# A change to a kernel

A Trainium2 kernel in Tile for eight cores. Each change is traced through the code before it is run; then its result is given, and at the end why.

## The inputs

From the reference program:

~~~python
kernel_name = 'mk_seq_postln_d1_jaxref_r8_38d937'
~~~

The reference program's inputs, by name, type and shape, before any split over the cores:

~~~text
L0_attn_u: bfloat16 [4, 1024, 128]
L0_attn_W_in: bfloat16 [256, 128]
L0_attn_log_lambda: bfloat16 [256]
L0_attn_W_out: bfloat16 [128, 256]
L0_attn_D: bfloat16 [128]
L0_ffn_ln1_w: bfloat16 [128]
L0_ffn_ln2_w: bfloat16 [128]
L0_ffn_Wq: bfloat16 [128, 128]
L0_ffn_bq: bfloat16 [128]
L0_ffn_Wk: bfloat16 [128, 32]
L0_ffn_bk: bfloat16 [32]
L0_ffn_Wv: bfloat16 [128, 32]
L0_ffn_bv: bfloat16 [32]
L0_ffn_qn_w: bfloat16 [8]
L0_ffn_kn_w: bfloat16 [8]
L0_ffn_Wg: bfloat16 [8, 8]
L0_ffn_bg: bfloat16 [8]
L0_ffn_Wo: bfloat16 [128, 128]
L0_ffn_bo: bfloat16 [128]
L0_ffn_Wr: bfloat16 [128, 8]
L0_ffn_br: bfloat16 [8]
L0_ffn_W1: bfloat16 [8, 128, 512]
L0_ffn_b1: bfloat16 [8, 512]
L0_ffn_W2: bfloat16 [8, 256, 128]
L0_ffn_b2: bfloat16 [8, 128]
~~~

## The kernel

This version passes the check below.

~~~python
import numpy as np
import ml_dtypes
import concourse.bass as bass
from concourse import mybir
BF = mybir.dt.bfloat16
F32 = mybir.dt.float32
I32 = mybir.dt.int32
ACTF = mybir.ActivationFunctionType
ALU = mybir.AluOpType
P = 128
NEG = -1.0e30
FILL = 368
LIM = 60.0
LIM_BITS = int(np.float32((LIM / 8.0 ** 0.5) ** 0.5).view(np.int32))
def input_shard_spec():
    return {"L0_attn_u": (("core_a", "core_b"), None, None)}
def _tables():
    inv_freq = 1.0 / 10000.0 ** (np.arange(0, 8, 2, dtype=np.float64) / 8.0)
    rope = np.zeros((2, P, 4, 2, 3, 8), np.float32)
    p = np.arange(P)
    for par in range(2):
        for c in range(4):
            toks = [256 * c + 2 * p + par]
            for b in range(2):
                toks.append(128 * (2 * c + b) + 2 * (p % 64) + np.where(p < 64, par, 1 - par))
            for h in range(3):
                f = toks[h][:, None] * inv_freq[None, :]
                rope[par, :, c, 0, h, :] = np.concatenate([np.cos(f), np.cos(f)], 1)
                rope[par, :, c, 1, h, :] = np.concatenate([-np.sin(f), np.sin(f)], 1)
    causal = np.zeros((2, P, P), np.float32)
    for par in range(2):
        keys = 2 * (p % 64) + np.where(p < 64, par, 1 - par)
        causal[par] = np.where(keys[None, :] <= 2 * (p[:, None] % 64) + par, 0.0, NEG)
    bdmask = (p[:, None] // 8 == p[None, :] // 8).astype(np.float32)
    rep = (np.arange(8)[:, None] == p[None, :] % 8).astype(np.float32)
    keep = np.where(causal[:, 0:64] == 0.0, 3.0e38, 0.0).transpose(0, 2, 1)
    return rope, causal, keep, bdmask, rep
def kernel(tc, ins, outs):
    nc = tc.nc
    bf = ml_dtypes.bfloat16
    rope_np, causal_np, keep_np, bd_np, rep_np = _tables()
    rk_np = np.concatenate([rope_np.reshape(2, P, 192), causal_np, keep_np], 2)
    rope_d = nc.inline_tensor(rk_np.astype(bf), "rope_c")
    bd_d = nc.inline_tensor(bd_np.astype(bf), "bd_c")
    rep_d = nc.inline_tensor(rep_np.astype(bf), "rep_c")
    u, W_in, ll, W_out, D = (ins["L0_attn_" + n] for n in ("u", "W_in", "log_lambda", "W_out", "D"))
    (ln1_w, ln2_w, Wq, bq, Wk, bk, Wv, bv, qn_w, kn_w, Wg, bg, Wo, bo, Wr, br, W1, b1, W2, b2) = (
        ins["L0_ffn_" + n]
        for n in "ln1_w ln2_w Wq bq Wk bk Wv bv qn_w kn_w Wg bg Wo bo Wr br W1 b1 W2 b2".split()
    )
    out = outs[0]
    E_ = mybir.EngineType
    V, S, G, T = nc.vector, nc.scalar, nc.gpsimd, nc.tensor
    def col(ap):
        return ap[:].unsqueeze(1)
    def row(ap, n=P):
        return ap[:].partition_broadcast(n)
    with (
        tc.sbuf_pool(name="const", bufs=1) as cp,
        tc.sbuf_pool(name="work", bufs=2) as wp,
        tc.sbuf_pool(name="pt", bufs=4) as pp,
        tc.psum_pool(name="ps_s", bufs=2) as ps_s,
        tc.psum_pool(name="ps_a", bufs=1) as ps_a,
        tc.psum_pool(name="ps_m", bufs=3) as ps_m,
    ):
        def mm(o, l, r, start=True, stop=True, **k):
            return T.matmul(o, l, r, start=start, stop=stop, skip_group_check=True, **k)
        def psm(shape, dt=F32):
            return ps_m.tile(shape, dt, name="psm", tag="psm")
        def ct(shape, dt, name):
            return cp.tile(shape, dt, name=name)
        u_nat = ct([P, 8, P], BF, "u_nat")
        uv = u[0].rearrange("(b p) d -> p b d", p=P)
        win_nat = ct([P, 2, P], BF, "win_nat")
        wout_nat = ct([P, P, 2], BF, "wout_nat")
        llt = ct([P, 2], BF, "llt")
        Dt = ct([P, 1], BF, "Dt")
        l1 = ct([P, 2], BF, "l1")
        wqkv_n = ct([P, 192], BF, "wqkv_n")
        bqkv = ct([P, 192], BF, "bqkv")
        wqk = ct([P, 2, 8], BF, "wqk")
        rk = ct([P, 384], BF, "rk")
        sm8 = ct([8, 12], BF, "sm8")
        eyeb = ct([P, P], BF, "eyeb")
        eye = ct([P, P], F32, "eye")
        onec = ct([P, 1], BF, "onec")
        epsc = ct([P, 3], F32, "epsc")
        qpd = ct([P, 4, 4, 128], BF, "qpd")
        kpd = ct([P, 8, 128], BF, "kpd")
        vaug = ct([P, 8, 4, 9], BF, "vaug")
        lam = ct([P, 2], F32, "lam")
        oml = ct([P, 2], F32, "oml")
        el = ct([P, 2], F32, "el")
        winT = ct([P, 256], BF, "winT")
        uT = ct([P, 4, 2, 64, 2], BF, "uT")
        xs = [ct([P, 4, 2, 64, 2], BF, f"xs{h}") for h in range(2)]
        KT = ct([P, 8, 4, P], BF, "KT")
        Q4 = ct([P, 4, 4, P], BF, "Q4")
        x1b = ct([P, 4, P], F32, "x1b")
        x1s = ct([P, 4, P], F32, "x1s")
        rope = ct([P, 4, 2, 24, 8], BF, "rope")
        w8 = ct([P, 8], F32, "w8")
        woc = ct([P, 2, P], BF, "woc")
        wot = ct([P, 2, P], F32, "wot")
        wom = ct([P, 2], F32, "wom")
        Df = ct([P, 2], F32, "Df")
        dc = ct([P, P], BF, "dc")
        l1f = ct([P, 2], F32, "l1f")
        wqkv = ct([P, 192], BF, "wqkv")
        rep = ct([8, P], BF, "rep")
        bdm = ct([P, P], BF, "bdm")
        bo_b = ct([P, P], BF, "bo_b")
        wo_n = ct([P, P], BF, "wo_n")
        wr_n = ct([P, 8], BF, "wr_n")
        br_b = ct([P, 8], BF, "br_b")
        w1 = ct([P, 8, 512], BF, "w1")
        w2 = ct([P, 8, 2, P], BF, "w2")
        b1p = ct([16, 512], BF, "b1p")
        b2p = ct([16, P], BF, "b2p")
        wmax = ct([1, 1], F32, "wmax")
        run = ct([P, 9], F32, "run")
        tri = ct([P, 2, P], F32, "tri")
        smax = ct([P, 4, 16], F32, "smax")
        wz = ct([P, 512], BF, "wz")
        wgr = ct([8, 16, 8], BF, "wgr")
        wgbd = ct([P, P], BF, "wgbd")
        bgn = ct([P, 1], F32, "bgn")
        wrf = ct([P, 8], F32, "wrf")
        gather = [ct([P, 8, P], BF, f"gather{c}") for c in range(4)]
        mine = [ct([P, P], BF, f"mine{c}") for c in range(4)]
        rkv = rk[:, 0:192].rearrange("p (c t h d) -> p c t h d", c=4, t=2, h=3)
        kpv = kpd[:].rearrange("p b (g r) -> p b g r", g=4)
        qpv = qpd[:].rearrange("p c j (g r) -> p c (j g) r", g=4)
        spar = nc.gpsimd.partition_id() % 2
        tpar = nc.tensor.partition_id() % 2
        tpar = nc.tensor.snap(tpar)
        toth = nc.tensor.snap(1 - tpar)
        def half(t, c, sel):
            return t[:, c, :, :, bass.ds(sel, 1)]
        def loads():
            D_ = nc.sync.dma_start
            D_(out=u_nat[:, 0:2, :], in_=uv[:, 0:2, :])
            nc.scalar.dma_start(out=wqk[:, 1, :], in_=row(kn_w))
            D_(out=wqk[:, 0, :], in_=row(qn_w))
            nc.scalar.dma_start(out=llt[:], in_=ll[:].rearrange("(p h) -> p h", h=2))
            D_(out=win_nat[:], in_=W_in[:, :].rearrange("(p h) d -> p h d", h=2))
            S.preload_act_table_set("natural_log_exp_and_others")
            D_(out=wout_nat[:], in_=W_out[:, :].rearrange("d (p h) -> d p h", h=2))
            nc.gpsimd.dma_start(
                out=rk[:], in_=rope_d[bass.ds(spar, 1), :, :].rearrange("o p a -> (o p) a"),
            )
            G.memset(qpd[:, 2:4], 0.0)
            D_(out=Dt[:], in_=col(D))
            D_(out=u_nat[:, 2:4, :], in_=uv[:, 2:4, :])
            D_(out=wqkv_n[:, 0:128], in_=Wq[:, :])
            D_(out=wqkv_n[:, 128:160], in_=Wk[:, :])
            D_(out=wqkv_n[:, 160:192], in_=Wv[:, :])
            D_(out=l1[:, 0:1], in_=col(ln1_w))
            D_(out=u_nat[:, 4:6, :], in_=uv[:, 4:6, :])
            D_(out=bqkv[:, 0:128], in_=row(bq))
            D_(out=bqkv[:, 128:160], in_=row(bk))
            D_(out=bqkv[:, 160:192], in_=row(bv))
            D_(out=u_nat[:, 6:8, :], in_=uv[:, 6:8, :])
            D_(out=sm8[:, 2:3], in_=col(bg))
            D_(out=sm8[:, 3:11], in_=Wg[:, :])
            D_(out=rep[:], in_=rep_d[:, :])
            D_(out=bdm[:], in_=bd_d[:, :])
            D_(out=l1[:, 1:2], in_=col(ln2_w))
            D_(out=bo_b[:], in_=row(bo))
            D_(out=wo_n[:], in_=Wo[:, :])
            D_(out=wr_n[:], in_=Wr[:, :])
            D_(out=br_b[:], in_=row(br))
            D_(out=w1[:], in_=W1[:, :, :].rearrange("e d f -> d e f"))
            D_(out=w2[:], in_=W2[:, :, :].rearrange("e (h f) d -> f e h d", h=2))
            D_(out=b1p[0:8, :], in_=b1[:, :])
            D_(out=b2p[8:16, :], in_=b2[:, :])
        def expand_rope(c):
            for t in range(2):
                wr_ = wp.tile([P, 1, 8], F32, name="wr_")
                G.tensor_tensor(wr_[:, 0, :], rkv[:, c, t, 0, :], w8[:], ALU.mult)
                G.tensor_copy(rope[:, c, t, 0:16, :], wr_[:].to_broadcast([P, 16, 8]))
            for t in range(2):
                G.tensor_copy(
                    rope[:, c, t, 16:24, :].rearrange("p (b g) d -> p b g d", b=2),
                    rkv[:, c, t, 1:3, :].unsqueeze(2).to_broadcast([P, 2, 4, 8]),
                )
        heads = {}
        def head_in(c):
            pt = psm([P, 1024], BF)
            for b in range(2):
                T.transpose(pt[:, 128 * b : 128 * b + 128], u_nat[:, 2 * c + b, :], eyeb[:])
            S.activation(uT[:, c].rearrange("p a b c -> p (a b c)"), pt[:, 0:256], ACTF.Copy)
        def head_proj(c):
            heads[c] = up = ps_s.tile([P, 2, 256], F32, name="hd", tag="sps")
            for h in range(2):
                mm(up[:, h, :], winT[:, 128 * h : 128 * h + 128], uT[:, c].rearrange("p a b c -> p (a b c)"))
        def head_out(c):
            up = cp.tile([P, 2, 256], F32, name=f"up{c}")
            S.activation(up[:], heads[c][:], ACTF.Copy)
            heads[c] = up
        def scan(c, h):
            up = heads[c]
            init = 0.0 if c == 0 else xs[h][:, c - 1, 1, 63, 1:2]
            V.tensor_tensor_scan(
                xs[h][:, c].rearrange("p a b c -> p (a b c)"),
                lam[:, h : h + 1].to_broadcast([P, 256]),
                up[:, h, :], init, ALU.mult, ALU.add,
            )
        def prep(c, lite=False):
            yield 0
            zc = psm([P, 512])
            zcv = zc[:, 0:256].rearrange("p (b s i) -> p b s i", b=2, s=2)
            sels = ((0, tpar), (1, toth))
            for s_, sel in sels:
                mm(zcv[:, :, s_, :], dc[:], half(uT, c, sel), start=(s_ == 0), stop=False)
                mm(zcv[:, :, s_, :], eyeb[:], half(uT, c, sel), start=False, stop=False)
            for h in range(2):
                for s_, sel in sels:
                    mm(zcv[:, :, s_, :], woc[:, h, :], half(xs[h], c, sel), start=False, stop=(h == 1))
            yield 1
            z32 = wp.tile([P, 2, 2, 64], F32, name="z32")
            zv = z32[:].rearrange("p a b c -> p (a b c)")
            if c < 2:
                S.activation(zv, zc[:, 0:256], ACTF.Copy)
            else:
                V.tensor_copy(zv, zc[:, 0:256])
            yield 0
            zof = wp.tile([P, 2, 64], F32, name="zof")
            zcb = wp.tile([P, 3, 2, 64], BF, name="zcb")
            zcv2 = zcb[:].rearrange("p k b i -> p k (b i)")
            zsq = wp.tile([P, 3, 2, 64], BF, name="zsq")
            zsv = zsq[:].rearrange("p k b i -> p k (b i)")
            V.tensor_copy(zcb[:, 0:2].rearrange("p k b i -> p (k b i)"), zv)
            if c < 2:
                S.activation(zsq[:, 0:2].rearrange("p k b i -> p (k b i)"), zv, ACTF.Square)
            else:
                V.tensor_tensor(zsq[:, 0:2].rearrange("p k b i -> p (k b i)"), zv, zv, ALU.mult)
            V.tensor_copy(zcb[:, 2], zcb[:, 0:2, 0, :])
            V.tensor_copy(zsq[:, 2], zsq[:, 0:2, 0, :])
            G.tensor_copy(zof[:], z32[:, :, 0, :])
            yield 1
            qk = zc
            st = zc[:, 256:259]
            zo = zc[:, 260:388]
            for b in range(2):
                mm(st[:, b : b + 1], zsv[:, b], onec[:])
            for b in range(2):
                o = qk[:, 128:256].rearrange("p (t b n) -> p b t n", t=2, b=2)[:, b]
                mm(o, zcv2[:, b], wqkv[:, 128:192].rearrange("p (t n) -> p t n", t=2))
            mm(qk[:, 0:128], zcv2[:, 2], wqkv[:, 0:128])
            mm(st[:, 2:3], zsv[:, 2], onec[:])
            if c >= 2 and not lite:
                T.transpose(zo, zof[:].rearrange("p b i -> p (b i)"), eye[:])
            yield 1
            vv = wp.tile([P, 4], F32, name="vv")
            S.activation(vv[:, 0:3], st, ACTF.Ln, scale=1.0 + 1e-6, bias=epsc[:, 0:1])
            av = wp.tile([P, 4], F32, name="av")
            S.activation(av[:, 0:3], vv[:, 0:3], ACTF.Exp, scale=-0.5)
            S.activation(vv[:, 3:4], st[:, 2:3], ACTF.Ln, bias=epsc[:, 1:2])
            S.activation(av[:, 3:4], vv[:, 3:4], ACTF.Exp, scale=-0.5)
            yield 1
            yield 2
            X = wp.tile([P, 192], BF, name="X")
            V.scalar_tensor_tensor(X[:, 0:128], qk[:, 0:128], av[:, 2:3], bqkv[:, 0:128], ALU.mult, ALU.add)
            for b in range(2):
                V.scalar_tensor_tensor(
                    X[:, 128 + 32 * b : 160 + 32 * b], qk[:, 128 + 32 * b : 160 + 32 * b], av[:, b : b + 1],
                    bqkv[:, 128:160], ALU.mult, ALU.add,
                )
            sq = wp.tile([P, 192], BF, name="sq")
            V.tensor_tensor(sq[:], X[:], X[:], ALU.mult)
            t1 = wp.tile([P, 192], BF, name="t1")
            V.tensor_tensor(t1[:], X[:], rope[:, c, 0].rearrange("p h d -> p (h d)"), ALU.mult)
            ss = wp.tile([P, 24], F32, name="ss")
            V.tensor_reduce(ss[:], sq[:].rearrange("p (h d) -> p h d", d=8), mybir.AxisListType.X, ALU.add)
            for b in range(2):
                V.scalar_tensor_tensor(
                    vaug[:, 2 * c + b, :, 0:8],
                    qk[:, 192 + 32 * b : 224 + 32 * b].rearrange("p (g d) -> p g d", d=8), av[:, b : b + 1],
                    bqkv[:, 160:192].rearrange("p (g d) -> p g d", d=8), ALU.mult, ALU.add,
                )
            yield 1
            if c < 2 and not lite:
                T.transpose(zo, zof[:].rearrange("p b i -> p (b i)"), eye[:])
            t2 = wp.tile([P, 192], BF, name="t2")
            t2v = t2[:].rearrange("p (h a d) -> p h a d", a=2, d=4)
            Xv = X[:].rearrange("p (h a d) -> p h a d", a=2, d=4)
            rv = rope[:, c, 1].rearrange("p h (a d) -> p h a d", a=2)
            for a in range(2):
                V.tensor_tensor(t2v[:, :, a, :], Xv[:, :, 1 - a, :], rv[:, :, a, :], ALU.mult)
            V.tensor_tensor(t1[:], t1[:], t2[:], ALU.add)
            yield 1
            yield 2
            S.activation(ss[:], ss[:], ACTF.Ln, scale=1.0 / 8, bias=epsc[:, 2:3])
            rr = wp.tile([P, 24], F32, name="rr")
            S.activation(rr[:], ss[:], ACTF.Exp, scale=-0.5)
            yield 1
            yield 2
            V.tensor_tensor(
                kpv[:, 2 * c : 2 * c + 2, :, 0:8],
                t1[:, 128:192].rearrange("p (b g d) -> p b g d", b=2, d=8),
                rr[:, 16:24].rearrange("p (b g) -> p b g", b=2).unsqueeze(3).to_broadcast([P, 2, 4, 8]),
                ALU.mult,
            )
            V.tensor_tensor(
                qpd[:, c].rearrange("p j (g r) -> p j g r", g=4)[:, :, :, 0:8],
                t1[:, 0:128].rearrange("p (g j d) -> p j g d", j=4, d=8),
                rr[:, 0:16].rearrange("p (g j) -> p j g", j=4).unsqueeze(3).to_broadcast([P, 4, 4, 8]),
                ALU.mult,
            )
            if c and not lite:
                V.tensor_scalar(x1s[:, c, :], zo, av[:, 3:4], None, ALU.mult)
            yield 1
            tk = psm([P, 1024], BF)
            if c == 0:
                tq = ps_s.tile([P, 2, 512], F32, name="tq", tag="sps")[:, 0, :].bitcast(BF)
            elif c == 1:
                tq = psm([P, 1024], BF)
            else:
                tq = tk[:, 256:768]
            for b in range(2):
                T.transpose(tk[:, 128 * b : 128 * b + 128], kpd[:, 2 * c + b, :], eyeb[:])
            for j in range(4):
                T.transpose(tq[:, 128 * j : 128 * j + 128], qpd[:, c, j, :], eyeb[:])
            yield 1
            def keys(g):
                r = slice(32 * g, 32 * g + 32)
                o, i = KT[r, 2 * c : 2 * c + 2, g, :], tk[r, 0:256].rearrange("p (b k) -> p b k", b=2)
                if c == 0 and g < 2:
                    S.activation(o, i, ACTF.Copy)
                else:
                    V.tensor_copy(o, i)
            keys(0)
            keys(1)
            if c == 1:
                S.activation(Q4[:, c].rearrange("p j q -> p (j q)"), tq[:, 0:512], ACTF.Copy)
            else:
                V.tensor_copy(Q4[:, c].rearrange("p j q -> p (j q)"), tq[:, 0:512])
            keys(2)
            keys(3)
            if c == 0 and not lite:
                V.tensor_scalar(x1s[:, c, :], zo, av[:, 3:4], None, ALU.mult)
            yield 1
        units = [(c, kb, gp) for c in range(4) for kb in range(2 * c + 2) for gp in range(2)]
        accs, prs, Os, spss = {}, {}, {}, {}
        busy = []
        def late(i):
            c, kb, gp = units[i]
            return kb >= 2 * c and (0 < c < 3)
        def score(i):
            c, kb, gp = units[i]
            q0 = 64 if kb == 2 * c + 1 else 0
            sps = spss[i] = ps_s.tile([P, 2, 4, P], F32, name="sps", tag="sps")
            for gi in range(2):
                mm(sps[:, gi, :, q0:128], KT[:, kb, 2 * gp + gi, :], Q4[:, c, :, q0:128], stop=kb < 2 * c or late(i))
                if kb >= 2 * c and not late(i):
                    mm(sps[:, gi, :, q0 : q0 + 64], rk[:, 192:320],
                       eyeb[:, 0:64].unsqueeze(1).to_broadcast([P, 4, 64]), start=False)
        def score_bound():
            V.tensor_reduce(wmax[:], wqk[0:1].rearrange("p a b -> p (a b)"), mybir.AxisListType.X, ALU.max,
                            apply_absolute_value=True)
        def big_scores():
            v = nc.values_load(wmax[:].bitcast(I32), engines=[E_.PE, E_.Activation, E_.DVE, E_.Pool])
            return v > LIM_BITS
        def row_max(c):
            for j in range(4):
                for b in range(c + 1):
                    t = ps_s.tile([P, 2, 4, P], F32, name="smx", tag="sps")
                    for k in range(2):
                        mm(t[:, k], Q4[:, c, j, :], KT[:, 2 * b + k, :, :])
                    if b == c:
                        V.tensor_tensor(t[:], t[:], tri[:].unsqueeze(2).to_broadcast([P, 2, 4, P]), ALU.add)
                    V.tensor_reduce(
                        smax[:, b, 4 * j : 4 * j + 4], t[:].rearrange("p b g k -> p g b k"), mybir.AxisListType.XY, ALU.max,
                    )
            V.tensor_reduce(
                qpv[:, c, :, 8], smax[:, 0 : c + 1, :].rearrange("p b h -> p h b"), mybir.AxisListType.X, ALU.max, negate=True,
            )
        def expo(i):
            c, kb, gp = units[i]
            q0 = 64 if kb == 2 * c + 1 else 0
            sps = spss.pop(i)
            pr = prs[i] = pp.tile([P, 2, 4, P], BF, name="pr")
            S.activation(
                pr[:].rearrange("p a j q -> p (a j) q")[:, :, q0:128],
                sps[:].rearrange("p a j q -> p (a j) q")[:, :, q0:128],
                ACTF.Exp,
            )
            if late(i):
                dq = pr[:].rearrange("p a j q -> p (a j) q")[:, :, q0 : q0 + 64]
                G.tensor_tensor(dq.bitcast(mybir.dt.int16), dq.bitcast(mybir.dt.int16),
                                rk[:, 320:384].bitcast(mybir.dt.int16).unsqueeze(1).to_broadcast([P, 8, 64]), ALU.min)
        def fill(c, k=1):
            for _ in range(k):
                mm(accs[c][:, 144 : 144 + FILL], eyeb[:], wz[:, 0:FILL], start=False, stop=False)
        def weigh(i):
            c, kb, gp = units[i]
            q0 = 64 if kb == 2 * c + 1 else 0
            pr = prs.pop(i)
            if c not in accs:
                accs[c] = ps_a.tile([P, 512], F32, name="acc", tag="acc")
            acc = accs[c][:, 0:144].rearrange("p (h d) -> p h d", d=9)
            last = kb == 2 * c + 1
            for gi in range(2):
                g = 2 * gp + gi
                for j in range(4):
                    mm(
                        acc[q0:128, 4 * g + j, :], pr[:, gi, j, q0:128], vaug[:, kb, g, :],
                        start=(kb == 0 and g == 0 and j == 0), stop=last,
                    )
            if busy:
                busy.clear()
            elif not (last and (gp == 1 or c == 3)):
                fill(c)
            if last and gp == 1:
                rden = wp.tile([P, 16], F32, name="rden")
                V.reciprocal(rden[:], acc[:, :, 8])
                O = Os[c] = wp.tile([P, 16, 8], BF, name="O")
                V.tensor_tensor(O[:], acc[:, :, 0:8], rden[:].unsqueeze(2).to_broadcast([P, 16, 8]), ALU.mult)
        def post(c):
            O = Os.pop(c)
            tail = c == 3
            def idle(k):
                if tail:
                    fill(3, k)
            pa = psm([P, 512])
            oT_ = pa[:, 0:64].bitcast(BF)
            T.transpose(oT_, O[:].rearrange("p h d -> p (h d)"), eyeb[:])
            G.tensor_tensor(x1b[:, c, :], x1s[:, c, :], bo_b[:], ALU.add)
            yield 1
            OT = wp.tile([P, P], BF, name="OT")
            V.tensor_copy(OT[:], oT_)
            yield 1
            gp_ = pa[:, 128:256]
            mm(gp_, wgbd[:], OT[:])
            xT = ps_s.tile([P, 512], F32, name="xT", tag="sps")[:, 0:128] if tail else pa[:, 0:128]
            if tail:
                mm(xT, x1b[:, c, :], eye[:], start=True, stop=False)
            idle(5)
            yield 1
            tg = wp.tile([P, P], F32, name="tg")
            S.activation(tg[:], gp_, ACTF.Exp, bias=bgn[:], scale=-1.0)
            yield 0 if tail else 1
            S.activation(tg[:], tg[:], ACTF.Ln, bias=1.0)
            yield 0
            S.activation(tg[:], tg[:], ACTF.Exp, scale=-1.0)
            yield 1
            if tail:
                yield 2
            og = wp.tile([P, P], BF, name="og")
            V.tensor_tensor(og[:], tg[:], OT[:], ALU.mult)
            yield 1
            if not tail:
                mm(xT, x1b[:, c, :], eye[:], start=True, stop=False)
            mm(xT, wo_n[:], og[:], start=False, stop=True)
            ao = pa[:, 256:384]
            mm(ao, og[:], wo_n[:])
            idle(2)
            yield 1
            xTf = wp.tile([P, P], F32, name="xTf")
            S.activation(xTf[:], xT, ACTF.Copy)
            x2 = wp.tile([P, P], F32, name="x2")
            V.tensor_tensor(x2[:], ao, x1b[:, c, :], ALU.add)
            junk = wp.tile([P, P], F32, name="junk")
            ms = wp.tile([P, 1], F32, name="ms")
            V.tensor_tensor_reduce(
                out=junk[:], in0=x2[:], in1=x2[:], op0=ALU.mult, op1=ALU.add, scale=1.0 / P, scalar=1e-6,
                accum_out=ms[:],
            )
            yield 1
            yield 2
            xTb = wp.tile([P, P], BF, name="xTb")
            V.tensor_scalar(xTb[:], xTf[:], l1f[:, 1:2], None, ALU.mult)
            lg = pa[:, 384:392]
            mm(lg, xTf[:], wrf[:])
            idle(5)
            r2 = wp.tile([P, 1], F32, name="r2")
            lm = wp.tile([P, 1], F32, name="lm")
            s2 = wp.tile([P, 1], F32, name="s2")
            S.activation(lm[:], ms[:], ACTF.Ln)
            S.activation(r2[:], lm[:], ACTF.Exp, scale=-0.5)
            S.activation(s2[:], lm[:], ACTF.Exp, scale=0.5)
            x12 = wp.tile([P, P], F32, name="x12")
            G.tensor_tensor(x12[:], x1s[:, c, :], x2[:], ALU.add)
            yield 1
            yield 2
            lgs = wp.tile([P, 8], F32, name="lgs")
            V.scalar_tensor_tensor(lgs[:], lg, r2[:], br_b[:], ALU.mult, ALU.add)
            V.tensor_tensor_scan(run[:, 1:9], lgs[:], lgs[:], run[:, 0:1], ALU.max, ALU.max)
            top = wp.tile([P, 2, 9], F32, name="top")
            V.tensor_scalar(top[:, 1, :], run[:], run[:, 8:9], r2[:], ALU.is_ge, ALU.mult)
            V.tensor_scalar(top[:, 0, :], run[:], run[:, 8:9], None, ALU.is_ge)
            oh = wp.tile([P, 16], BF, name="oh")
            V.tensor_tensor(oh[:].rearrange("p (a e) -> p a e", a=2), top[:, :, 1:9], top[:, :, 0:8], ALU.subtract)
            yield 1
            mk = wp.tile([P, 8, P], BF, name="mk")
            hm = wp.tile([P, 8, P], BF, name="hm")
            mb = [None, None]
            def mask(i):
                t = ps_s.tile([P, 2, 4, P], F32, name="mbs", tag="sps")[:, 0] if tail else psm([P, 4, P])[:]
                mb[i] = t
                for e in range(4):
                    k = 8 + 4 * i + e
                    mm(mb[i][:, e, :], oh[:, k : k + 1].to_broadcast([P, P]), eyeb[:])
            def mask_out(i):
                if i == 0 or tail:
                    S.activation(mk[:, 4 * i : 4 * i + 4, :], mb[i], ACTF.Copy)
                else:
                    V.tensor_copy(mk[:, 4 * i : 4 * i + 4, :], mb[i])
            def mask_in(i):
                for e in ((0, 2), (2, 4)) if tail and i == 0 else ((0, 4),):
                    r = slice(4 * i + e[0], 4 * i + e[1])
                    V.tensor_tensor(
                        hm[:, r, :], mb[i][:, e[0] : e[1], :] if tail else mk[:, r, :],
                        xTb[:].unsqueeze(1).to_broadcast([P, e[1] - e[0], P]), ALU.mult,
                    )
            yield 2
            yield 2
            mask(0)
            oT = pa[:, 400:464].bitcast(BF)
            if tail:
                mask(1)
            T.transpose(oT[0:16, :], oh[:], eyeb[:])
            ohT = wp.tile([16, P], BF, name="ohT")
            if tail:
                yield 0
                mask_in(0)
                mask_in(1)
                mask_out(0)
                mask_out(1)
                V.tensor_copy(ohT[:], oT[0:16, :])
            else:
                yield 1
                mask_out(0)
                V.tensor_copy(ohT[:], oT[0:16, :])
                yield 1
                mask(1)
                yield 1
                mask_in(0)
                mask_out(1)
                mask_in(1)
            yield 1
            uu = psm([P, 4, P])
            def up_(e):
                busy.append(0)
                for f in range(4):
                    mm(uu[:, f, :], w1[:, e, 128 * f : 128 * f + 128], hm[:, e, :],
                       start=(e == 0 and f == 0), stop=False)
            for e in range(8):
                up_(e)
                if e < 7:
                    yield 1
            for f in (2, 3, 0, 1):
                mm(uu[:, f, :], b1p[:, 128 * f : 128 * f + 128], ohT[:], start=False, stop=True)
            yy = pa[:, 0:128]
            mm(yy, ohT[:], b2p[:], start=True, stop=False)
            yield 0
            idle(6)
            yield 1
            tt = wp.tile([P, 2, P], F32, name="tt")
            parts = (0, 1) if tail else (slice(0, 2),)
            for h in parts:
                S.activation(tt[:, h], uu[:, 2:4][:, h], ACTF.Exp, scale=-1.0)
            yield 0
            for h in parts:
                S.activation(tt[:, h], tt[:, h], ACTF.Ln, bias=1.0)
            yield 0
            for h in parts:
                S.activation(tt[:, h], tt[:, h], ACTF.Exp, scale=-1.0)
            yield 1
            yield 2
            yield 2
            act = wp.tile([P, 2, P], BF, name="act")
            if not tail:
                V.tensor_tensor(act[:], tt[:], uu[:, 0:2, :], ALU.mult)
            else:
                V.tensor_tensor(act[:, 0], tt[:, 0], uu[:, 0, :], ALU.mult)
            yield 0
            am = wp.tile([P, 2, 8, P], BF, name="am")
            def am_(h, a=0, b=8):
                V.tensor_tensor(
                    am[:, h, a:b], mk[:, a:b], act[:, h, :].unsqueeze(1).to_broadcast([P, b - a, P]), ALU.mult
                )
            def down(h):
                busy.append(0)
                for e in range(8):
                    mm(yy, am[:, h, e, :], w2[:, e, h, :], start=False, stop=(h == 1 and e == 7))
            if c < 2:
                am_(0)
                yield 1
                yield 2
                am_(1)
                down(0)
                yield 1
                yield 2
            else:
                am_(0, 0, 4)
                yield 0
                am_(0, 4, 8)
                yield 0
                if tail:
                    V.tensor_tensor(act[:, 1], tt[:, 1], uu[:, 1, :], ALU.mult)
                am_(1, 0, 4)
                if not tail:
                    yield 0
                    down(0)
                    yield 0
                am_(1, 4, 8)
                yield 0
                if tail:
                    down(0)
            down(1)
            yield 1
            yield 2
            z2 = wp.tile([P, P], F32, name="z2")
            V.scalar_tensor_tensor(z2[:], yy, s2[:], x12[:], ALU.mult, ALU.add)
            yield 0
            bs = wp.tile([P, 6], F32, name="bs")
            V.bn_stats(bs[:], z2[:])
            yield 0
            mv = wp.tile([P, 2], F32, name="mv")
            V.bn_aggr(mv[:], bs[:])
            yield 1
            yield 2
            rf = wp.tile([P, 1], F32, name="rf")
            S.activation(rf[:], mv[:, 1:2], ACTF.Ln, bias=epsc[:, 1:2])
            S.activation(rf[:], rf[:], ACTF.Exp, scale=-0.5)
            if c == 2:
                nm = wp.tile([P, 2], F32, name="nm")
                G.tensor_scalar(nm[:, 0:1], mv[:, 0:1], -1.0, None, ALU.mult)
                S.activation(nm[:, 1:2], nm[:, 0:1], ACTF.Copy, scale=rf[:])
                S.activation(mine[c][:], z2[:], ACTF.Identity, scale=rf[:], bias=nm[:, 1:2])
            else:
                yield 1
                yield 2
                V.tensor_scalar(mine[c][:], z2[:], mv[:, 0:1], rf[:], ALU.subtract, ALU.mult)
            send(c)
        ov = out[:, :, :].rearrange("b (c p s) d -> c p b (s d)", c=4, s=2)
        def send(c):
            with tc.collective(replica_groups=[list(range(8))], shared_outs=[gather[c][:]], sems=1) as cc:
                (recv,) = cc.sems
                inc = cc.remote_dma_broadcast_einops(gather[c][:], mine[c][:], remote_sem=recv, repeat="R p f -> S p R f")
                cc.wait_inc(recv, inc, acquire=[gather[c][:]])
            nc.sync.dma_start(out=ov[c], in_=gather[c][:].rearrange("p (b s) d -> p b (s d)", s=2))
        def late_weights():
            V.tensor_copy(wgr[:], sm8[:, 3:11].unsqueeze(1).to_broadcast([8, 16, 8]))
            V.tensor_copy(l1f[:, 1:2], l1[:, 1:2])
            V.tensor_scalar(wrf[:], wr_n[:], l1f[:, 1:2], None, ALU.mult)
            yield
            pt = psm([P, 512])
            mm(pt[:, 0:128], rep[:], wgr[:].rearrange("p a b -> p (a b)"))
            mm(pt[:, 128:129], rep[:], sm8[:, 2:3])
            yield
            V.tensor_tensor(wgbd[:], pt[:, 0:128], bdm[:], ALU.mult)
            V.tensor_scalar(bgn[:], pt[:, 128:129], -1.0, None, ALU.mult)
            yield
        def warm(k):
            t = psm([P, 512])
            for _ in range(k):
                mm(t[:], eyeb[:], wz[:])
        def step(g, n=1):
            for _ in range(n):
                while next(g, 1) == 2:
                    pass
        def advance(g):
            while next(g, 1) == 0:
                pass
        def first():
            pt = psm([P, 1024], BF)
            for h in range(2):
                T.transpose(pt[:, 128 * h : 128 * h + 128], win_nat[:, h, :], eyeb[:])
            V.tensor_copy(winT[:], pt[:, 0:256])
            S.activation(el[:], llt[:], ACTF.Exp, scale=-1.0)
            S.activation(
                KT[:, 0:4].rearrange("p b g k -> p b (g k)"), wz[:].unsqueeze(1).to_broadcast([P, 4, 512]), ACTF.Copy,
            )
            V.tensor_scalar_add(el[:], el[:], 1.0)
            V.reciprocal(lam[:], el[:])
            V.tensor_scalar(oml[:], lam[:], -1.0, 1.0, ALU.mult, ALU.add)
            head_proj(0)
            pt = psm([P, 1024], BF)
            for h in range(2):
                T.transpose(pt[:, 128 * h : 128 * h + 128], wout_nat[:, :, h], eyeb[:])
            for h in range(2):
                S.activation(wot[:, h, :], pt[:, 128 * h : 128 * h + 128], ACTF.Copy, scale=oml[:, h : h + 1],
                             accum_out=wom[:, h : h + 1])
            scan(0, 0)
            V.tensor_copy(Df[:, 0:1], Dt[:])
            V.tensor_scalar(Df[:, 1:2], Dt[:], 1.0 / P, 1.0 / P, ALU.mult, ALU.add)
            V.tensor_scalar(dc[:], eye[:], Df[:, 0:1], Df[:, 1:2], ALU.mult, ALU.subtract)
            scan(0, 1)
            V.tensor_scalar(wom[:], wom[:], 1.0 / P, None, ALU.mult)
            for h in range(2):
                V.tensor_scalar(woc[:, h, :], wot[:, h, :], wom[:, h : h + 1], None, ALU.subtract)
        def ones():
            G.memset(kpv[:, :, :, 8], 1.0)
            G.memset(vaug[:, :, :, 8], 1.0)
        def w8_():
            G.tensor_tensor(w8[:], wqk[:, 0, :], wqk[:, 1, :], ALU.mult)
            G.tensor_scalar(w8[:], w8[:], 8.0 ** -0.5, None, ALU.mult)
        def wqkv_():
            V.tensor_copy(l1f[:, 0:1], l1[:, 0:1])
            V.tensor_scalar(wqkv[:], wqkv_n[:], l1f[:, 0:1], None, ALU.mult)
        def take_max():
            first()
            ones()
            w8_()
            wqkv_()
            G.memset(KT[:, 4:8], 0.0)
            G.memset(tri[:], 0.0)
            G.memset(tri[0:64, 1, :], NEG)
            for b in range(2):
                r = slice(64 * b, 64 * b + 64)
                G.tensor_copy(tri[r, b, :], rk[r, 192:320])
            for c in range(4):
                if c:
                    head_in(c)
                    head_proj(c)
                    for h in range(2):
                        scan(c, h)
                expand_rope(c)
                for _ in prep(c, lite=True):
                    pass
                row_max(c)
        with tc.manual_schedule(engines={E_.PE, E_.Activation, E_.DVE, E_.Pool}):
            W = (2, 1, 2, 2, 2)
            V.memset(eyeb[:], 0.0)
            G.affine_select(eyeb[:], eyeb[:], pattern=[[-1, P]], compare_op=ALU.not_equal, fill=1.0, base=0,
                            channel_multiplier=1)
            V.memset(onec[:], 1.0 / P)
            for k, e in enumerate((1e-11, 1e-5, 1e-6)):
                V.memset(epsc[:, k : k + 1], e)
            V.memset(run[:, 0:1], -3.0e38)
            V.memset(wz[:], 0.0)
            V.memset(b1p[:], 0.0)
            V.memset(b2p[:], 0.0)
            loads()
            V.tensor_copy(eye[:], eyeb[:])
            V.memset(kpd[:], 0.0)
            V.memset(qpd[:, 0:2], 0.0)
            score_bound()
            head_in(0)
            big = big_scores()
            with tc.If(big):
                take_max()
            first()
            head_in(1)
            warm(2)
            head_proj(1)
            ones()
            w8_()
            expand_rope(0)
            pr_ = [prep(c) for c in range(4)]
            p0, p1 = pr_[0], pr_[1]
            head_in(2)
            step(p0, 2)
            wqkv_()
            scan(1, 0)
            step(p0, 2)
            head_proj(2)
            expand_rope(1)
            step(p0)
            head_out(2)
            step(p0)
            scan(1, 1)
            head_in(3)
            step(p1, 3)
            scan(2, 0)
            step(p0)
            step(p1)
            head_proj(3)
            step(p0, 2)
            step(p1, 2)
            step(p0)
            step(p0)
            step(p0)
            head_out(3)
            G.memset(KT[:, 4:8], 0.0)
            expand_rope(2)
            expand_rope(3)
            n = len(units)
            lw = late_weights()
            gens = [(3, pr_[2]), (6, pr_[3])]
            scans = {0: (2, 1), 2: (3, 0), 3: (3, 1)}
            begin = {0: 6, 1: 14, 2: 26}
            score(0)
            for i in range(n):
                c = units[i][0]
                short = c in (1, 2) and units[i][1] == 2 * c + 1
                live = [g for t, g in gens if i >= t]
                if i >= n - 2:
                    live = []
                expo(i)
                if i + 1 < n:
                    if units[i + 1][0] != c:
                        step(pr_[c + 1], 40)
                    score(i + 1)
                if i < 4:
                    step(p1, 2)
                for g in live:
                    advance(g)
                if i >= 2:
                    weigh(i - 2)
                    k = units[i - 2][0]
                    if k != units[i - 1][0]:
                        gens.append((begin[k], post(k)))
                if i < 4:
                    step(p1)
                if i in scans:
                    scan(*scans[i])
                if 3 <= i < 6:
                    next(lw)
                for g in () if short else live:
                    advance(g)
            weigh(n - 2)
            weigh(n - 1)
            p2, p3 = gens[-1][1], post(3)
            for q, k in (
                (p2, 1), (p3, 1), (p2, 2), (p3, 2),
                (p3, 1), (p2, 1), (p3, 1), (p2, 1), (p3, 1), (p2, 1),
                (p3, 1), (p2, 1), (p3, 3), (p2, 1), (p3, 1),
                (p2, 2), (p3, 1), (p2, 1), (p3, 1), (p2, 1), (p3, 8), (p2, 1),
                (p3, 4), (p2, 2), (p3, 1), (p2, 2), (p3, 20),
            ):
                step(q, k)
~~~

## The check

Each version is built for the chip and then run in the instruction-level simulator with its race detector on. The run must end, and the outputs must be finite and agree with the reference within bounds. A version can fail by a data race, a semaphore race, a deadlock, NaN or inf, wrong values, a read of memory that it has not written, or a refusal by the build. The simulator fills memory that was never written with NaN and refuses most reads of bytes that still belong to an earlier tile. Tile gives a tile its slot at its first write; tiles of one tag take their slots in the order in which the code first writes them, while other ready work may be reordered; a deadlock over slots is found when the kernel is built.

## Change 1, to the kernel above

~~~diff
--- before.py
+++ after.py
@@ -797,7 +797,7 @@
                     score(i + 1)
                 if i < 4:
                     step(p1, 2)
-                for g in live:
+                for g in () if short else live:
                     advance(g)
                 if i >= 2:
                     weigh(i - 2)
~~~

### Trace

1. The single hunk is in the main unit loop: `for g in live:` before `weigh` becomes `for g in () if short else live:`. It touches no operand, shape or semaphore directly. It moves the issue position of generator chunks (`prep`, `post`), and with them the first writes and last reads of tag `psm` (3 slots), tag `sps` and the `work` tiles.

2. Which trips change? `units` has 4, 8, 12 and 16 entries, so c=1 covers i=4..11, c=2 covers 12..23 and c=3 covers 24..39. `short` needs kb == 2c+1 with c in (1, 2), giving i = 10, 11, 22, 23. The second loop already skipped those trips, so each live generator got one advance there; now it gets none. Other trips still give two.

3. Does a generator go unfinished? For c<2, `post` consumes one `advance` per nonzero yield, and `send(c)` falls in advance 40. post(0) starts at i=6: 8 advances by i=9, 20 over 12..21, then 12 over 24..29, reaching 40 at i=29. post(1) starts at 14: 16 by i=21, then 24 over 24..35. Both finish before `live = []` at i=38. post(2) starts at 26, after every short trip, so the closing step list meets it unchanged. All sends still occur.

4. Is `prep` late for its scores? prep(2) starts at i=3 and finishes at i=9. prep(3) had eight advances by i=9, pauses at 10 and 11, and finishes at i=14 rather than 13. Units of c=3 are first scored at i=23. `step(pr_[c + 1], 40)` would also complete any remainder. This closes.

5. Now the `psm` slots. Within `post`, `pa` is first written in advance 1 and last read by `z2` in advance 36. `mask(0)` is written in 15 and drained in 16; `mask(1)` is written in 17 and drained in 18. `uu` is first written in 19, filled through 26, and last read by `V.tensor_tensor(act[:], tt[:], uu[:, 0:2, :], ALU.mult)` in 30. Two overlapping posts hold two `pa` tiles, leaving one slot for masks or `uu`.

6. Early overlap: prep(3)'s `zc` is last read in its advance 11 at i=13, and its `tk` is drained at i=14 in the first half, before post(1) writes its `pa` there. At i=15 post(0)'s mask is the third tile. No conflict yet.

7. Trip 21, old code: post(0) had 8 + 2 + 18 = 28 advances before i=21, so it ran 29 in the first half and 30 in the second. post(1), with 14 advances done, ran 15 in the first half. PE's `mask(0)` waited for post(0)'s `uu`; the releasing DVE multiply came in the second half, with post(0) ahead of post(1) in `live`. It therefore preceded post(1)'s advance 16 on DVE. Its inputs `tt` and `uu` were already issued, so the wait ended.

8. Trip 21, new code: post(0) has 8 + 18 = 26 advances before it, so it runs 27 and 28; advances 29 and 30 fall at i=24. post(1) still runs 15 and 16 at i=21. All three slots then hold post(0)'s `pa`, post(1)'s `pa` and post(0)'s `uu`. Who can free one? The earliest is the `uu` multiply, now at i=24 in the second half; post(0)'s `pa` goes later still.

9. Can DVE reach that multiply? Before it in DVE's code order stands post(1)'s advance 16: `V.tensor_copy(ohT[:], oT[0:16, :])`. Its source is `T.transpose(oT[0:16, :], oh[:], eyeb[:])`, which PE has after `mask(0)`. `tc.manual_schedule(engines={...})` names both PE and DVE, so their written order is the schedule. The cycle is: `mask(0)` waits for the `uu` slot, the slot waits for the DVE multiply, the multiply stands behind the `ohT` copy, and the copy needs a PE transpose behind `mask(0)`.

10. Could other DVE work hide this? `weigh(21)` and `weigh(20)` at i=22, 23 also sit on PE behind the blocked mask, and the c=2 `V.reciprocal(rden[:], acc[:, :, 8])` precedes the multiply too. The Trainium skill describes VectorE's queue as strict FIFO, so the chip would not jump these either.

11. Weighing: completion counts, `prep` timing and values hold. The slot cycle is fixed by code order at i=21 and precedes any computed result. The forecast is a deadlock over `psm`, found at build.

Verdict before the run: it deadlocks (chance of passing: 5 in 100).

### Result

The version deadlocked.

~~~text
concourse.bass_interp.DeadlockException: Deadlock detected!
Tile psm_1596 (needed by I-1597, InstMatmult from kernel.py::67) is waiting for a slot of tag 'psm' (without tag= or offset=, a tile's tag is its name) of pool 'ps_m' (bufs=3); all of that tag's slots are held by psm_1159, psm_1397, psm_1469.
If the tiles on a line above must be live at the same time, raise bufs= for their tag or give some of them another tag.
Core 0, ins I-1598, InstMatmult from kernel.py::67 deadlocked waiting for instruction I-1597, InstMatmult from kernel.py::67 to start in instruction I-1598
Core 0, ins I-1599, InstMatmult from kernel.py::67 deadlocked waiting for instruction I-1598, InstMatmult from kernel.py::67 to start in instruction I-1599
Core 0, ins I-1601, InstMatmult from kernel.py::523 deadlocked waiting for instruction I-1600, InstMatmult from kernel.py::67 to start in instruction I-1601
Core 0, ins I-1603, InstMatmult from kernel.py::67 deadlocked waiting for instruction I-1601, InstMatmult from kernel.py::523 to start in instruction I-1603
Core 0, ins I-1605, InstMatmult from kernel.py::67 deadlocked waiting for instruction I-1604, InstMatmult from concourse/kernel
~~~

## Trying a fix

Steps 8 and 9: psm_1596, wanted by I-1597, is likely post(1)'s `mask(0)`; psm_1159, psm_1397 and psm_1469 likely are the two `pa` and post(0)'s `uu`. A repair must return the skipped advances right after the short trips, since PSUM has no bank left for a fourth slot.

~~~diff
--- before.py
+++ after.py
@@ -798,5 +798,5 @@
                 if i < 4:
                     step(p1, 2)
-                for g in () if short else live:
+                for g in () if short else live * (2 if i in (12, 13, 24, 25) else 1):
                     advance(g)
                 if i >= 2:
~~~

Short trips stay empty. Trips 12 and 13 restore post(0) to 14 advances and prep(3) to 14, so trip 21 again starts with counts 28 and 14. Trips 24 and 25 bring post(0) to 36 and post(1) to 22, so post(0)'s `pa` is free before post(2) writes its own at 26; that second wait would otherwise have shown. Alternating generators keeps each slot's release ahead in DVE order. The doubled trips are the remaining risk, a small one. Chance of passing: 91 in 100.

The patched version was refused by the build.

~~~text
(TensorTensor: I-1219)Source Kernel "test_kernel:timed_kernel"File "kernel.py",line 391 [ERROR] [NCC_EBIR039] Integer operation min with dtype int16 not supported on Pool engine - This operation/dtype combination is not supported on Pool engine. Bitwise ops (and, or, xor, not) are only supported on DVE for 32-bit integers. abs_value_int is a unary op and not valid for TensorTensor.
~~~

### A second try, on top of the first

The run shows that the build no longer stops at the `psm` wait and now refuses something else. The first patch touches only advance counts. The refusal names I-1219, a TensorTensor at line 391: an integer `min` of dtype int16 on the Pool engine. The only such instruction printed is in `expo`, `G.tensor_tensor(dq.bitcast(mybir.dt.int16), ...)` with `ALU.min`, issued for `late` units. Neither change 1 nor the first patch touches it. The operands are non-negative: `dq` is an Exp output and the table half `rk[:, 320:384]` holds 0 or 3.0e38, so ordering bf16 values gives the same minimum as ordering their bit patterns, infinity included. A repair can keep the same minimum in a supported form. The bf16 form on VectorE removes both the integer dtype and the Pool engine; a multiply would turn infinity times 0 into NaN.

~~~diff
--- before.py
+++ after.py
@@ -389,6 +389,6 @@
             if late(i):
                 dq = pr[:].rearrange("p a j q -> p (a j) q")[:, :, q0 : q0 + 64]
-                G.tensor_tensor(dq.bitcast(mybir.dt.int16), dq.bitcast(mybir.dt.int16),
-                                rk[:, 320:384].bitcast(mybir.dt.int16).unsqueeze(1).to_broadcast([P, 8, 64]), ALU.min)
+                V.tensor_tensor(dq, dq,
+                                rk[:, 320:384].unsqueeze(1).to_broadcast([P, 8, 64]), ALU.min)
         def fill(c, k=1):
             for _ in range(k):
~~~

No integer operation stays on Pool, and values are unchanged. The new risk is DVE order: each minimum now waits there for its Exp and so for its score. Late units are 8 to 11 and 20 to 23. In trip 21 the minimum stands before `mask(0)` of post(1), and in trip 22 after the `uu` multiply that frees the slot, so no cycle forms. Another build refusal could still follow. Chance of passing: 86 in 100.

The patched version passed the check.

The pass confirms both patches together, not on a chip. The patch cures the slot cycle. It gives up the even pace after short trips, and Pool's share of the masking. "A repair must return the skipped advances right after the short trips" is too strong: advances within them would do. The kernel that passed has the same int16 `min`, so why it was refused here stays open.

## Why change 1 failed

The deciding rule comes from code and message: `tc.manual_schedule` fixes the order of PE and DVE, and neither the instruction that frees a slot for the waiting tile nor anything it needs may stand behind the waiting first write, or behind an instruction that depends on that write or on work queued behind it. In the kernel before the change the unskipped first loop gave post(0) 28 advances before i=21, so its advance 30 preceded post(1)'s 16.

The refusal after the first patch has its own rule, as the build message puts it: Pool takes no integer `min` of dtype int16, though the kernel that passed has the same `min`.

On a chip. The build stops while the instructions are being ordered, so no program exists and nothing reaches a chip.

The trace in hindsight. The forecast was right, and by the right cause. Steps 8 and 9 decided it, and the count of nonzero yields confirms their advances.

Step 10 is false in "the c=2 `V.reciprocal(rden[:], acc[:, :, 8])` precedes the multiply too". That reciprocal is issued by weigh(23) at i=25, after the multiply at i=24. Its "`weigh(21)` and `weigh(20)` at i=22, 23" also reverses the trips: weigh(20) is at 22 and weigh(21) at 23. The cycle needs neither. Step 1 also names tag `sps` wrongly: the chunks that move belong to prep(3), post(0) and post(1), and none of these allocates an `sps` tile.

The trace stops at the first cycle. By the count a second stood behind it: under change 1 post(0) reaches advance 36 at i=27, while post(2) wants its `pa` at i=26 and its `OT` copy on DVE follows in the same trip. No run showed that one. The patched version brings advance 36 back to i=25. The int16 refusal was outside the trace, since change 1 leaves that line alone. The pass of the patched version includes the values, which the deadlocked build never computed.

To carry over. When a change skips generator advances in a hand-ordered loop, recount, trip by trip, which generator first releases a slot of the shared tag. Then check that neither this release nor anything it needs stands, on any engine, behind the waiting first write or behind an instruction that depends on that write or on work queued behind it. Carry the count past the first cycle, since a later one may stand behind it.
